# A change to a kernel

A Trainium2 kernel in raw Bass. Each change is traced through the code before it is run; then its result is given, and at the end why.

## The inputs

From the reference program:

~~~python
kernel_name = 'mk_adaln_d2_jaxref_r8_4f40ed'
~~~

The reference program's inputs, by name, type and shape:

~~~text
L0_attn_x: float32 [16, 512, 128]
L0_attn_w_attn: float32 [128, 384]
L0_attn_w_proj: float32 [128, 128]
L0_ffn_W_r: float32 [128, 128]
L0_ffn_W_k: float32 [128, 128]
L0_ffn_W_v: float32 [128, 128]
L0_ffn_mu_r: float32 [128]
L0_ffn_mu_k: float32 [128]
L0_c: float32 [16, 128]
L0_wmod: float32 [128, 768]
L1_attn_Wq: float32 [128, 128]
L1_attn_Wk: float32 [128, 128]
L1_attn_Wv: float32 [128, 128]
L1_attn_Wg: float32 [128, 128]
L1_attn_Wo: float32 [128, 128]
L1_attn_gn_w: float32 [128]
L1_attn_gn_b: float32 [128]
L1_ffn_Wqkv: float32 [384, 128]
L1_ffn_bqkv: float32 [384]
L1_ffn_Wo: float32 [128, 128]
L1_ffn_bo: float32 [128]
L1_ffn_g1: float32 [128]
L1_ffn_be1: float32 [128]
L1_ffn_g2: float32 [128]
L1_ffn_be2: float32 [128]
L1_ffn_Wg: float32 [8, 128]
L1_ffn_W1: float32 [8, 128, 512]
L1_ffn_b1: float32 [8, 512]
L1_ffn_W2: float32 [8, 512, 128]
L1_ffn_b2: float32 [8, 128]
L1_c: float32 [16, 128]
L1_wmod: float32 [128, 768]
~~~

## The kernel

This version passes the check below. Parts that the changes do not touch are left out, as marked.

~~~python
from contextlib import ExitStack
import concourse.bass as bass
from concourse import mybir
F32 = mybir.dt.float32
I32 = mybir.dt.int32
U32 = mybir.dt.uint32
ALU = mybir.AluOpType
ACT = mybir.ActivationFunctionType
AX = mybir.AxisListType
B, T, C = 16, 512, 128
P = 128
TPB = T // P
NT = B * TPB
# ... lines 14 to 18 left out
E, DF = 8, 512
FC = DF // P
SLOTS = 71
CAP = B * T + P
TO, RS, MR, XO, GO = P, P + 1, P + 2, P + 3, 2 * P + 3
ROW = 3 * P + 3
NEG = -2.0 ** 100
PE_ = P + E
ds = bass.ds
# ... lines 28 to 36 left out
        sb = lambda n, s, d=F32: ctx.enter_context(nc.sbuf_tensor(n, s, d))
        sem = lambda n: ctx.enter_context(nc.semaphore(n))
# ... lines 39 to 164 left out
                def link(ins):
                    count[0] += 1
                    ins.then_inc(chain, 1)
                    v.wait_ge(chain, count[0])
# ... lines 169 to 203 left out
def finish_stats_vector(v, K, var_ready, std_ready, rstd_ready, part=0, n=slice(0, NT)):
# ... lines 205 to 219 left out
def finish_stats_scalar(act, K, var_ready, std_ready, rstd_ready, part=0, n=slice(0, NT)):
# ... lines 221 to 226 left out
def attention(nc, A, K, layer):
# ... lines 228 to 231 left out
    K.cleared = sorted(nc.released_uncleared_semaphores)
    with ExitStack() as ctx:
        sb = lambda n, s, d=F32: ctx.enter_context(nc.sbuf_tensor(f"a{layer}_{n}", s, d))
        sem = lambda n: ctx.enter_context(nc.semaphore(f"a{layer}_{n}"))
        pb = lambda n: ctx.enter_context(nc.psum_tensor(f"a{layer}_{n}", [P, 512], F32))
        pS = [pb(f"pS{c}") for c in range(3)]
        pR, pT, pQ, pI, pO = pb("pR"), pb("pT"), pb("pQ"), pb("pI"), pb("pO")
# ... lines 239 to 244 left out
        R = sb("R", [P, H, J])
# ... lines 246 to 265 left out
        half_done, tab_in = sem("half_done"), sem("tab_in")
        xn_ready, xn_T, hT_ready = sem("xn_ready"), sem("xn_T"), sem("hT_ready")
        qkv_ps, v_ready, e_ready, qk_ready = sem("qkv_ps"), sem("v_ready"), sem("e_ready"), sem("qk_ready")
        ones_set, relu_done = sem("ones_set"), sem("relu_done")
# ... lines 270 to 281 left out
        def tile(t, n):
            return t[:, ds(n, 1), :].rearrange("p a f -> p (a f)")
# ... lines 284 to 510 left out
        def pe_batch(pe, b, last=False, first=False):
# ... lines 512 to 531 left out
        def act_batch(act, b, half, last=False, more=True):
# ... lines 533 to 554 left out
        def vec_batch(v, b, last=False):
            for t in range(TPB):
                before, out, done = near(b, t, -1), near(b, t, -3), near(b, t, -4)
# ... lines 558 to 579 left out
        def pool_batch(pool, b, half, last=False):
# ... lines 581 to 589 left out
        with nc.Block() as block:
# ... lines 591 to 686 left out
            def _(sp):
                if layer == 0:
# ... lines 689 to 696 left out
                    sp.dma_start(K.w1[:, :, DF + FC:], A["L1_ffn_b2"].rearrange("(a e) f -> a e f", a=1)
                                 .to_broadcast([P, E, P])).then_inc(tab_in, 16)
                    sp.wait_ge(tab_in, 10 * 16)
                if layer == 1:
                    by_batch = A["xs"].rearrange("(t p b) f -> b p t f", p=P, t=TPB)
                    by_group = A["xs"].rearrange("(g n p) f -> g p n f", p=P, n=4)
                    with sp.Fori(0, B - 1) as b:
                        sp.wait_ge(x_done, 4 * b + 4)
                        sp.dma_start(by_batch[ds(b, 1), :, :, :].rearrange("o p t f -> (o p) t f"),
                                     K.X[:, ds(4 * b, 4), :]).then_inc(x_out, 16)
                    for t in range(TPB):
                        sp.wait_ge(x_done, 4 * (B - 1) + t + 1)
                        sp.dma_start(by_batch[B - 1, :, t, :], K.X[:, 4 * (B - 1) + t, :]).then_inc(x_out, 16)
                        if t == 0:
                            sp.wait_ge(x_out, 16 * B)
                            for g in range(4):
                                sp.dma_start(K.X[:, 4 * g:4 * g + 4, :], by_group[g]).then_inc(x_back, 16)
# ... lines 714 to 716 left out
def token_shift_ffn(nc, A, K):
    with ExitStack() as ctx:
        sb = lambda n, s, d=F32: ctx.enter_context(nc.sbuf_tensor(f"f_{n}", s, d))
        sem = lambda n: ctx.enter_context(nc.semaphore(f"f_{n}"))
        pb = lambda n: [ctx.enter_context(nc.psum_tensor(f"f_{n}{i}", [P, 512], F32)) for i in range(2)]
        pT, pK, pR, pV = pb("pT"), pb("pK"), pb("pR"), pb("pV")
# ... lines 723 to 740 left out
        def act_normalise(act, b):
            for t in range(TPB):
                wait(act, xn_T, 4 * b - 3 + t)
                act.activation(xn[:, t, :], K.X[:, ds(4 * b + t, 1), :].rearrange("p a f -> p (a f)"), ACT.Identity,
                               bias=K.nmr[:, ds(4 * b + t, 1)], scale=K.rstd[:, ds(4 * b + t, 1)]).then_inc(xn_ready, 1)
        def act_h(act, b, p):
            act.wait_ge(xn_T, 4 * b + 4)
            wait(act, xr_ready, b - 1)
            act.activation(h[:, p, 1:T + 1], pT[p][:, :], ACT.Identity, bias=K.mod[:, SB0, ds(b, 1)],
                           scale=K.mod[:, CB0, ds(b, 1)]).then_inc(h_ready, 1)
        def pe_h(pe, b, p):
            for t in range(TPB):
# ... lines 753 to 755 left out
                pe.transpose(pT[p][:, t * P:(t + 1) * P], xn[:, t, :], K.ident[:, :]).then_inc(xn_T, 1)
        def pool_diff(pool, b, p):
            pool.wait_ge(h_ready, b + 1)
            wait(pool, xr_ready, b - 1)
            pool.tensor_tensor(d[:, p, :], h[:, p, 1:T + 1], h[:, p, 0:T], ALU.subtract).then_inc(d_ready, 1)
        def vec_mix(v, b, p):
            v.wait_ge(d_ready, b + 1)
            wait(v, k_ps, b - 1)
            v.scalar_tensor_tensor(out=xk[:, p, :], in0=d[:, p, :], scalar=K.cols[:, MU_K:MU_K + 1],
                                   in1=h[:, p, 0:T], op0=ALU.mult, op1=ALU.add).then_inc(xk_ready, 1)
            wait(v, r_ps, b - 1)
            v.scalar_tensor_tensor(out=xr[:, p, :], in0=d[:, p, :], scalar=K.cols[:, MU_R:MU_R + 1],
                                   in1=h[:, p, 0:T], op0=ALU.mult, op1=ALU.add).then_inc(xr_ready, 1)
# ... lines 769 to 797 left out
        def vec_gate(v, b, p):
# ... lines 799 to 801 left out
            v.tensor_tensor(vm[:, p, :], pV[p][:, :], sg[:, p, :], ALU.mult).then_inc(vm_ready, 1)
# ... lines 803 to 809 left out
        def pe_rows(pe):
            pe.wait_ge(prep_set, 2)
            for e in range(E):
                at = 32 * (e % 4)
# ... lines 814 to 834 left out
        def vec_columns(v):
# ... lines 836 to 841 left out
            for i, to in enumerate((BQ, BK)):
                v.tensor_tensor(K.cols[:, to:to + 1], K.cols[:, to:to + 1], bias_ps[i][:, 0:1], ALU.subtract).then_inc(prep_done, 1)
            v.tensor_scalar(K.cols[:, BVO:BVO + 1], bias_ps[2][:, 0:1], -1.0, None, ALU.mult).then_inc(prep_done, 1)
# ... lines 845 to 857 left out
        def there(b):
            return not isinstance(b, int) or 0 <= b < B
# ... lines 860 to 877 left out
        def vec_step(v, s, p):
            if there(s + 1):
                vec_mix(v, s + 1, 1 - p)
            if there(s - 1):
                vec_gate(v, s - 1, 1 - p)
            if there(s - 2):
                vec_stats(v, s - 2)
            if there(s - 1):
                vec_residual(v, s - 1, 1 - p)
# ... lines 887 to 889 left out
        def run(e, step, between=None):
            step(e, 0, 0)
            if between:
                between(e)
            step(e, 1, 1)
            with e.Fori(1, B // 2 - 2) as i:
                step(e, 2 * i, 0)
                step(e, 2 * i + 1, 1)
            for s in range(B - 4, B + 1):
                step(e, s, s % 2)
        with nc.Block() as block:
# ... lines 901 to 927 left out
            def _(pool):
                pool.tensor_copy(be1[:, :], K.cols[:, BE1:BE1 + 1].to_broadcast([P, P])).then_inc(prep_set, 1)
                pool.tensor_scalar(wg1[:, :], K.wg8[:, :], K.cols[:, G1:G1 + 1], None, ALU.mult).then_inc(prep_set, 1)
                b2 = K.w1[:, :, DF + FC:]
                pool.wait_ge(rstd_ready, 2)
                pool.tensor_tensor(b2, b2, K.rows[:, 1, :].unsqueeze(1).to_broadcast([P, E, P]), ALU.add).then_inc(b2_done, 1)
# ... lines 934 to 942 left out
def attend_and_route(nc, A, K, slot_row, expert, out):
    G = NT // 4
    left = sorted(set(nc.released_uncleared_semaphores) - set(K.cleared))
    UG, RG, VG = 7, 6, 5
    with ExitStack() as ctx:
        sb = lambda n, s, d=F32: ctx.enter_context(nc.sbuf_tensor(f"m_{n}", s, d))
        sem = lambda n: ctx.enter_context(nc.semaphore(f"m_{n}"))
        pb = lambda n: ctx.enter_context(nc.psum_tensor(f"m_{n}", [P, 512], F32))
        pT, pq, pk, pS, pO = (pb(n) for n in ("pT", "pq", "pk", "pS", "pO"))
# ... lines 952 to 961 left out
        U, S = sb("U", [P, 4 * UG, P]), sb("S", [P, 4 * RG, ROW])
# ... lines 963 to 970 left out
        x_in = [sem(f"x_in{g}") for g in range(G)]
# ... lines 972 to 980 left out
        before, ones, steps = (sb(n, [P, P]) for n in ("before", "ones", "steps"))
        tie, caps, ids = sb("tie", [P, E]), sb("caps", [P, E]), sb("ids", [P, NT])
        c8, ubn = K.c8, sb("ubn", [P, 4, 6])
        uln, umv, pick, raw = sb("uln", [P, 8]), sb("umv", [P, 16, 2]), sb("pick", [P, 8, E]), sb("raw", [P, 16, E])
        gb = sb("gb", [P, P])
        best, posf = sb("best", [P, 8]), sb("posf", [P, 8])
# ... lines 987 to 995 stand in the diff
        ln_ready, uln_ready = sem("ln"), sem("uln")
        chain, hot_ready, pos_ps, pos_read, dest_ready = (sem("chain"), sem("hot_ready"), sem("pos_ps"), sem("pos_read"),
# ... lines 998 to 1004 stand in the diff
        over = lambda row: row.unsqueeze(1).to_broadcast([P, 4, P])
        by_e = lambda t, n: t.unsqueeze(2).to_broadcast([P, n, E])
        ring = lambda g: slice(4 * (g % RG), 4 * (g % RG) + 4)
        pair = lambda r: span(r, RG)
# ... lines 1009 to 1018 left out
        def vec_x_var(v, part, n):
            mean0, m20, mean1, m21 = (K.bn[:, n, i] for i in (1, 2, 4, 5))
            v.tensor_tensor(K.diff[:, n], mean0, mean1, ALU.subtract).then_inc(var_ready, 1)
            v.tensor_tensor(K.var[:, n], m20, m21, ALU.add).then_inc(var_ready, 1)
            v.wait_ge(var_ready, 5 * part + 2)
            v.scalar_tensor_tensor(out=K.std[:, n], in0=K.diff[:, n], scalar=P / 4.0, in1=K.diff[:, n],
                                   op0=ALU.mult, op1=ALU.mult).then_inc(var_ready, 1)
# ... lines 1026 to 1028 left out
        def vec_x_offset(v, part, n):
            v.wait_ge(std_ready, part + 1)
            v.wait_ge(var_ready, 5 * part + 5)
            v.scalar_tensor_tensor(out=K.nmr[:, n], in0=K.diff[:, n], scalar=-0.5, in1=K.rstd[:, n],
                                   op0=ALU.mult, op1=ALU.mult).then_inc(rstd_ready, 1)
        def act_xn(act, g):
            wait(act, h1_ready, g)
            wait(act, rstd_ready, sum(1 for _, lo, hi in PARTS.values() if g >= lo))
            for t in range(4):
                act.activation(xn[:, t, :], K.X[:, ds(4 * g + t, 1), :].rearrange("p a f -> p (a f)"), ACT.Identity,
                               bias=K.nmr[:, ds(4 * g + t, 1)], scale=K.rstd[:, ds(4 * g + t, 1)]).then_inc(xn_ready, 1)
        def pool_scale(pool, g):
# ... lines 1041 to 1043 left out
            pool.tensor_tensor(U[:, held(g), :], xn[:, :, :], over(K.tab[:, 1, :]), ALU.mult).then_inc(h1_ready, 1)
# ... lines 1045 to 1058 left out
        def act_hT(act, g):
            act.wait_ge(h_T, g + 1)
            wait(act, v_ps, g)
            act.activation(hT[:, :], pT[:, :], ACT.Copy).then_inc(hT_ready, 1)
        def pe_qk(pe, g):
            pe.wait_ge(hT_ready, g + 1)
            wait(pe, q_ready, g)
            pe.matmul(pq[:, :], K.W[:, W_FQ, :], hT[:, :], start=True, stop=True).then_inc(q_ps, 1)
            wait(pe, kc_ready, g)
            pe.matmul(pk[:, :], K.W[:, W_FK, :], hT[:, :], start=True, stop=True).then_inc(k_ps, 1)
# ... lines 1069 to 1076 left out
        def act_q(act, g):
            act.wait_ge(q_ps, g + 1)
            wait(act, s_ps, g - 1)
            act.activation(qT[:, g % 2, :], pq[:, :], ACT.Identity, bias=K.cols[:, BQ:BQ + 1]).then_inc(q_ready, 1)
        def act_k(act, g):
# ... lines 1082 to 1084 left out
            act.activation(kc[:, g % 2, :], pk[:, :], ACT.Identity, bias=K.cols[:, BK:BK + 1]).then_inc(kc_ready, 1)
# ... lines 1086 to 1091 left out
        def act_v(act, g):
# ... lines 1093 to 1095 left out
            act.activation(v_[:, g % VG, :, :], pv, ACT.Copy).then_inc(v_ready, 1)
        def pe_scores(pe, g):
# ... lines 1098 to 1100 left out
            wait(pe, hot_ready, (g - 3) // 2)
# ... lines 1102 to 1105 left out
            for t in range(4):
                for c in range(4):
                    at = t * P + 32 * c
# ... lines 1109 to 1112 left out
        def vec_max(v, g):
            v.wait_ge(s_ps, g + 1)
            v.tensor_reduce(mx[:, :], pS[:, :].rearrange("p (a s) -> p a s", s=32), AX.X, ALU.max).then_inc(mx_ready, 1)
        def vec_shift(v, g):
            v.wait_ge(mx_ready, g + 1)
            wait(v, ex_ready, g)
            v.tensor_tensor(sm[:, :, :], pS[:, :].rearrange("p (a s) -> p a s", s=32),
                            mx[:, :].unsqueeze(2).to_broadcast([P, 16, 32]), ALU.subtract).then_inc(sm_ready, 1)
        def act_exp(act, g):
            act.wait_ge(sm_ready, g + 1)
            wait(act, pn_ready, g)
            act.activation(flat(ex), flat(sm), ACT.Exp, scale=float(FD) ** -0.5).then_inc(ex_ready, 1)
        def vec_total(v, g):
            v.wait_ge(ex_ready, g + 1)
            wait(v, rc_ready, g)
            v.tensor_reduce(sm_sum[:, :], ex[:, :, :], AX.X, ALU.add).then_inc(sum_ready, 1)
        def vec_reciprocal(v, g):
# ... lines 1130 to 1132 left out
            wait(v, hot_ready, (g - 2) // 2)
            v.reciprocal(rc, sm_sum[:, :]).then_inc(rc_ready, 1)
        def vec_probs(v, g):
            v.wait_ge(rc_ready, g + 1)
            wait(v, pc_ready, g)
            v.tensor_tensor(pn[:, :, :], ex[:, :, :], rc.unsqueeze(2).to_broadcast([P, 16, 32]),
                            ALU.mult).then_inc(pn_ready, 1)
# ... lines 1140 to 1151 left out
        def pe_values(pe, g):
# ... lines 1153 to 1155 left out
            for t in range(4):
                for hd in range(FH):
                    at = t * P + 32 * hd
# ... lines 1159 to 1162 left out
        def act_o(act, g):
            act.wait_ge(o_ps, g + 1)
            wait(act, w_ps, g)
            act.activation(oT[:, :], pO[:, :], ACT.Identity, bias=K.cols[:, BVO:BVO + 1]).then_inc(oT_ready, 1)
        def pe_out(pe, g):
            pe.wait_ge(oT_ready, g + 1)
            pe.wait_ge(v_ready, min(g + 4, G))
# ... lines 1170 to 1174 left out
        def vec_u(v, g):
            v.wait_ge(w_ps, g + 1)
            v.wait_ge(h_ready, g + 1)
            if g >= RG:
                v.wait_ge(rows_out[g % RG], 64 * (g // RG))
            v.tensor_tensor(S[:, ring(g), 0:P], pU[:, :, 0:P], U[:, held(g), :], ALU.add).then_inc(u_ready, 1)
        def vec_logits(v, g):
            v.wait_ge(w_ps, g + 1)
            v.wait_ge(v_ready, g + 1)
            wait(v, hot_ready, g // 2 - 1)
            v.tensor_tensor(raw[:, 4 * (g % 4):4 * (g % 4) + 4, :], pU[:, :, P:], v_[:, g % VG, :, P:], ALU.add)\
             .then_inc(lg_ready, 1)
        def vec_stats(v, g):
            v.wait_ge(u_ready, g + 1)
# ... lines 1189 to 1201 stand in the diff
            wait(act, rstd_done, r)
            act.activation(uln[:, 0:n], umv[:, half(r), 1], ACT.Ln, bias=K.eps[:, 0:1]).then_inc(uln_ready, 1)
            act.wait_ge(uln_ready, r + 1)
            act.activation(S[:, pair(r), RS], uln[:, 0:n], ACT.Exp, scale=-0.5).then_inc(rstd_done, 1)
        def vec_choose(v, link, r):
            n = tiles(r)
            ties = tie[:, :].unsqueeze(1).to_broadcast([P, n, E])
# ... lines 1209 to 1212 left out
            v.wait_ge(sm_ready, min(2 * r + 5, G))
            if r == G // 2 - 1:
                link(v.memset(hot[:, :, 5:9], 0.0))
            v.scalar_tensor_tensor(out=S[:, pair(r), MR], in0=umv[:, half(r), 0], scalar=-1.0, in1=S[:, pair(r), RS],
                                   op0=ALU.mult, op1=ALU.mult).then_inc(mr_done, 1)
# ... lines 1218 to 1224 left out
            v.tensor_tensor_scan(upto[:, :, :].rearrange("p e n -> p (e n)"), reset[:, :, :].rearrange("p e n -> p (e n)"),
                                 hot[:, :, :].rearrange("p e n -> p (e n)"), 0.0, ALU.mult, ALU.add).then_inc(hot_ready, 1)
        def pe_rank(pe, r):
            pe.wait_ge(hot_ready, r + 1)
            wait(pe, pos_read, r)
            if r == 0:
                pe.wait_ge(tab_in, 5 * 16)
                pe.wait_ge(ones_set, 1)
            pe.matmul(pos, before[:, :], hot[:, :, 1:9], start=True, stop=False)
            pe.matmul(pos, ones[:, :], upto[:, :, 0:8], start=False, stop=True).then_inc(pos_ps, 1)
        def vec_dest(v, link, r):
            n, at = tiles(r), 4 * (groups(r)[0] % 2)
            v.wait_ge(pos_ps, r + 1)
            wait(v, hot_ready, r + 1)
            v.tensor_tensor(pick[:, 0:n, :], pos[:, :, 0:n].rearrange("p e n -> p n e"),
                            hot[:, :, 1:1 + n].rearrange("p e n -> p n e"), ALU.mult).then_inc(pos_read, 1)
            v.wait_ge(pos_read, r + 1)
            link(v.tensor_reduce(posf[:, 0:n], pick[:, 0:n, :], AX.X, ALU.add))
            for g in groups(r):
                if g >= 4:
                    v.wait_ge(rows_out[(g - 4) % RG], 64 * ((g - 4) // RG + 1))
# ... lines 1246 to 1254 stand in the diff
                pool.wait_ge(place_done, g + 1)
                pool.wait_ge(rstd_done, unit(g) + 1)
                pool.wait_ge(mr_done, unit(g) + 1)
                pool.wait_ge(u_ready, g + 1)
                pool.wait_ge(xb_in[g % RG], 16 * (g // RG + 1))
                pool.wait_ge(gate_in[g % RG], 16)
            at = 4 * (g % 2) + t
# ... lines 1262 to 1267 stand in the diff
            return 0 <= g < G
        def pe_step(pe, s):
            if there(s):
                pe_scores(pe, s)
# ... lines 1272 to 1280 left out
            if even(s - 4) and s < G:
# ... lines 1282 to 1284 left out
        def act_step(act, s):
# ... lines 1286 to 1294 left out
            if s == G - 1 or s == G:
                act_rstd(act, s - 9)
            if there(s - 1):
                act_o(act, s - 1)
            if there(s + 3):
# ... lines 1300 to 1305 stand in the diff
                act_rstd(act, s - 9)
            if 0 <= s < E:
# ... lines 1308 to 1316 stand in the diff
                    v.wait_ge(x_in[g], 16)
                for n in range(4 * g, 4 * g + 4):
                    tile_stats(v, K, K.X, n, stats)
        def vec_step(v, s, link):
            if there(s - 2):
                vec_u(v, s - 2)
                vec_logits(v, s - 2)
                vec_stats(v, s - 2)
            if even(s - 5) and s < G:
                vec_dest(v, link, (s - 5) // 2)
            if there(s):
                vec_max(v, s)
                vec_shift(v, s)
            if there(s - 2):
                vec_var(v, s - 2)
            x_stats(v, s)
            if s in PARTS:
                v.wait_ge(stats, 4 * (PARTS[s][2] - 2))
                vec_x_var(v, *part_of(s))
            if even(s - 4) and s < G:
                vec_choose(v, link, (s - 4) // 2)
            if there(s):
                vec_total(v, s)
                vec_reciprocal(v, s)
                vec_probs(v, s)
                vec_transpose(v, s)
            if s in PARTS:
                vec_x_offset(v, *part_of(s))
            if s == G or s == G + 1:
                vec_dest(v, link, s - 10)
            if G - 1 <= s <= G + 1:
                vec_choose(v, link, s - 9)
            if s == G + 1:
                vec_dest(v, link, s - 9)
        def pool_step(pool, s):
            if s >= G - 4:
                if there(s - 5):
                    pool_row(pool, s - 5, 0)
                pool.wait_ge(s_ps, min(s + 1, G))
                if there(s + 3):
                    pool_xb(pool, s + 3)
                if there(s - 5):
                    pool_row(pool, s - 5, 1)
                    pool.wait_ge(o_ps, min(s, G))
                    pool_row(pool, s - 5, 2)
                    pool.wait_ge(w_ps, min(s, G - 1))
# ... lines 1363 to 1380 left out
        def run(e, step, before={}):
            for s in range(-4, G + 5):
                if s in before:
                    before[s]()
                step(e, s)
        slots_ready = sem("slots_ready")
        bank = [rows_ps[:, 512 * i:512 * i + 512] for i in range(3)]
        expert_pool, expert_sp, expert_pe, expert_act, expert_vec = experts(
            nc, ctx, A, K, [pT, pq, pk, pO, pS, bank[2], bank[1], bank[0]], S, slot_row, expert, out)
        with nc.Block() as block:
            @block.sync
            def _(sp):
                xs = A["xs"].rearrange("(g n p) f -> g p n f", p=P, n=4)
                for g in range(4, G):
                    sp.dma_start(K.X[:, 4 * g:4 * g + 4, :], xs[g]).then_inc(x_in[g], 16)
                sp.dma_start(before[:, :], A["k_before"]).then_inc(tab_in, 16)
                sp.dma_start(caps[:, :], A["k_caps"]).then_inc(tab_in, 16)
                sp.dma_start(steps[:, :], A["k_steps"]).then_inc(tab_in, 16)
                sp.dma_start(tie[:, :], A["k_tie"]).then_inc(tab_in, 16)
                sp.dma_start(ids[:, :], A["k_ids"]).then_inc(tab_in, 16)
                def sp_xb(sp, g):
                    sp.wait_ge(xb_ready, g + 1)
                    if g >= RG:
                        sp.wait_ge(rows_out[g % RG], 64 * (g // RG))
                    sp.dma_start(S[:, ring(g), XO:GO], K.X[:, 4 * g:4 * g + 4, :]).then_inc(xb_in[g % RG], 16)
                def sp_step(sp, s):
                    if there(s + 2):
                        sp_kx(sp, s + 2)
                    if there(s - 2):
                        sp_xb(sp, s - 2)
# ... lines 1411 to 1419 stand in the diff
                for i in range(RG):
                    sp.wait_ge(rows_out[i], 64 * ((G - 1 - i) // RG + 1))
                expert_sp(sp)
            @block.tensor
            def _(pe):
                run(pe, pe_step)
                pe.wait_ge(pos_read, 9)
                pe.matmul(sums, ones[:, :], upto[:, :, 8], start=True, stop=True).then_inc(sum_ps, 1)
                for ready, n in ((hT_ready, G), (q_ready, G), (kc_ready, G), (oT_ready, G), (u_ready, G), (lg_ready, G),
                                 (hot_ready, G // 2 + 1), (slots_ready, 2)):
                    pe.wait_ge(ready, n)
                expert_pe(pe)
            @block.scalar
# ... lines 1433 to 1441 stand in the diff
                act.wait_ge(scaled, E)
                expert_act(act)
            @block.vector
            def _(v):
                count = [0]
                def link(ins):
                    count[0] += 1
                    ins.then_inc(chain, 1)
                    v.wait_ge(chain, count[0])
                v.tensor_tensor(gb[:, :], K.rows[:, 3, :], K.tab[:, 2, :], ALU.mult).then_inc(gate_done, 1)
                def set_tables():
                    v.wait_ge(tab_in, 5 * 16)
# ... lines 1454 to 1470 stand in the diff
                link(v.tensor_scalar(fill_t[:, :], fill_i[:, :], 7, 7, ALU.logical_shift_right, ALU.logical_shift_left))
                link(v.tensor_copy(fill, fill_t[:, :]))
                link(v.tensor_tensor_scan(ends, ones[:, 0:E], fill, 0.0, ALU.mult, ALU.add))
                link(v.tensor_scalar(spare, fill, -1.0, float(CAP), ALU.mult, ALU.add))
                link(v.tensor_tensor(beyond, ends.unsqueeze(1).to_broadcast([P, SLOTS, E]),
                                     steps[:, 0:SLOTS].unsqueeze(2).to_broadcast([P, SLOTS, E]), ALU.is_le))
# ... lines 1477 to 1486 stand in the diff
            @block.gpsimd
            def _(pool):
                pool.tensor_copy(mask[:, :], K.mask[:, :]).then_inc(mask_ready, 1)
                pool.memset(ones[:, :], 1.0).then_inc(ones_set, 1)
                clear_semaphores(pool, left)
                run(pool, pool_step)
                expert_pool(pool)
def experts(nc, ctx, A, K, banks, yl, slot_row, expert, out):
    ROWS = 20
    with ExitStack():
        sb = lambda n, s, d=F32: ctx.enter_context(nc.sbuf_tensor(f"x_{n}", s, d))
        sem = lambda n: ctx.enter_context(nc.semaphore(f"x_{n}"))
        pT, pA, pB, pZ = (banks[2 * i:2 * i + 2] for i in range(4))
        keys, probs = (t[:, :, :, :].rearrange("p i h n -> p (i h n)") for t in (K.kx, K.ax))
        part = lambda t, at, n, w: t[:, at:at + n * w].rearrange("p (n w) -> p n w", w=w)
        W1 = DF + FC + P
        w1, hT, yT = part(keys, 0, 4, W1), part(keys, 4 * W1, 2, DF), part(keys, 4 * W1 + 2 * DF, 2, P)
        yn, o, yb, u, tm = (part(probs, at * P, n, P) for at, n in ((0, 6), (6, 4), (10, 4), (14, 8), (22, 2)))
        place = sb("place", [P, SLOTS], U32)
        bn, mv = sb("bn", [P, 4, 6]), sb("mv", [P, 2, 4, 2])
        sd, rs = sb("sd", [P, 4]), sb("rs", [P, 2, 4])
        yg_ready, yn_ready, place_ready = sem("yg_ready"), sem("yn_ready"), sem("place_ready")
        y_in, z_out = [sem(f"y_in{s}") for s in range(ROWS)], [sem(f"z_out{s}") for s in range(4)]
        y_T, yT_ready, w1_ready, h_ps, h_act, h_vec, z_ps = (
            sem(n) for n in ("y_T", "yT_ready", "w1_ready", "h_ps", "h_act", "h_vec", "z_ps"))
        yb_ready, u_ready, bn_ready, mv_ready, sd_ready, rs_ready, tm_ready, o_ready = (
            sem(n) for n in ("yb_ready", "u_ready", "bn_ready", "mv_ready", "sd_ready", "rs_ready", "tm_ready", "o_ready"))
        half = FC // 2 * P
        token_rows = out.rearrange("b t f -> (b t) f")
        def load_expert(e, j):
            return e.value_load(expert[0:1, j:j + 1], min_val=0, max_val=E - 1)
# ... lines 1518 to 1524 stand in the diff
                sp.wait_ge(place_ready, (j - ROWS) // 4 + 1)
            sp.dma_start(yl[:, j % ROWS, :], A["ys"][ds(at, P), :]).then_inc(y_in[j % ROWS], 16)
        def act_yn(act, j):
            y_arrived(act, j)
            wait(act, y_T, j - 5)
            wait(act, yg_ready, j - 5)
            r = j % ROWS
            act.activation(yn[:, j % 6, :], yl[:, r, 0:P], ACT.Identity, bias=yl[:, r, MR:MR + 1],
                           scale=yl[:, r, RS:RS + 1]).then_inc(yn_ready, 1)
        def pe_T(pe, j):
            pe.wait_ge(yn_ready, j + 1)
            wait(pe, yT_ready, j - 1)
            pe.transpose(pT[j % 2][:, 0:P], yn[:, j % 6, :], K.ident[:, :]).then_inc(y_T, 1)
        def act_yT(act, j):
            act.wait_ge(y_T, j + 1)
            wait(act, h_ps, j - 1)
            act.activation(yT[:, j % 2, :], pT[j % 2][:, 0:P], ACT.Copy).then_inc(yT_ready, 1)
# ... lines 1542 to 1548 left out
        def vec_yg(v, j):
            v.wait_ge(yn_ready, j + 1)
            wait(v, u_ready, j - 3)
            v.tensor_tensor(yb[:, j % 4, :], yn[:, j % 6, :], K.rows[:, 0, :], ALU.mult).then_inc(yg_ready, 1)
        def vec_yb(v, j):
            v.wait_ge(yg_ready, j + 1)
# ... lines 1555 to 1596 left out
        def vec_mv(v, r):
            v.wait_ge(bn_ready, min(4 * r + 4, SLOTS))
# ... lines 1599 to 1602 left out
        def act_sd(act, r):
            act.wait_ge(mv_ready, min(4 * r + 4, SLOTS))
# ... lines 1605 to 1610 left out
        def vec_tm(v, j):
            r, s = j // 4, j % 4
            v.wait_ge(mv_ready, min(4 * r + 4, SLOTS))
            y_arrived(v, j)
            wait(v, o_ready, j - 1)
            v.scalar_tensor_tensor(out=tm[:, j % 2, :], in0=u[:, j % 8, :], scalar=mv[:, r % 2, s, 0:1],
                                   in1=yl[:, j % ROWS, GO:], op0=ALU.subtract, op1=ALU.mult).then_inc(tm_ready, 1)
        def vec_o(v, j):
# ... lines 1619 to 1622 left out
                v.wait_ge(z_out[s], 16 * r)
            v.scalar_tensor_tensor(out=o[:, s, :], in0=tm[:, j % 2, :], scalar=rs[:, r % 2, s:s + 1],
                                   in1=yl[:, j % ROWS, XO:GO], op0=ALU.mult, op1=ALU.add).then_inc(o_ready, 1)
        def pool_places(pool, r):
            n, at = min(4, SLOTS - 4 * r), 4 * r % ROWS
            for j in range(4 * r, 4 * r + n):
                y_arrived(pool, j)
            pool.tensor_copy(place[:, 4 * r:4 * r + n], yl[:, at:at + n, TO]).then_inc(place_ready, 1)
        def pool_scatter(pool, j):
            pool.wait_ge(o_ready, j + 1)
            pool.wait_ge(place_ready, j // 4 + 1)
            pool.indirect_dma_start(out=token_rows, out_offset=bass.IndirectOffsetOnAxis(ap=place[:, j:j + 1], axis=0),
                                    in_=o[:, j % 4, :], in_offset=None, bounds_check=B * T - 1, oob_is_err=False)\
                .then_inc(z_out[j % 4], 16)
        def run_pool(pool):
            pool_places(pool, 0)
            for j in range(SLOTS):
                if j % 4 == 0 and j + 4 < SLOTS:
                    pool_places(pool, j // 4 + 1)
                pool_scatter(pool, j)
            for s in range(4):
                pool.wait_ge(z_out[s], 16 * ((SLOTS + 3 - s) // 4))
        def run_sp(sp):
            for j in range(SLOTS):
                sp_rows(sp, j)
        def run_pe(pe):
# ... lines 1649 to 1651 left out
            for j in range(SLOTS):
                e = load_expert(pe, j)
                if j + 2 < SLOTS:
                    pe_T(pe, j + 2)
                if j + 1 < SLOTS:
                    pe_h(pe, j + 1)
                pe_z(pe, j, e)
# ... lines 1659 to 1669 stand in the diff
                if j + 4 < SLOTS:
                    act_yn(act, j + 4)
                if j + 1 < SLOTS:
                    act_h(act, j + 1)
                if j + 3 < SLOTS:
# ... lines 1675 to 1677 left out
            act_sd(act, (SLOTS - 1) // 4)
        def run_v(v):
# ... lines 1680 to 1682 left out
            for j in range(SLOTS):
# ... lines 1684 to 1697 left out
            vec_mv(v, (SLOTS - 1) // 4)
            vec_rs(v, (SLOTS - 1) // 4)
            for j in range(SLOTS - 4, SLOTS):
# ... lines 1701 to 1703 left out
def constants():
    import numpy as np
    k = {}
    i = np.arange(P)
# ... lines 1708 to 1714 stand in the diff
    k["k_steps"] = np.tile(P * np.arange(P, dtype=np.float32)[None, :], (P, 1))
    k["k_centre"] = (np.eye(P) - (i[:, None] // D == i[None, :] // D) / D).astype(np.float32)
    k["k_blk"] = np.repeat((i[:, None] // D == np.arange(H)[None, :]).astype(np.float32), 9, axis=1)
    inv = (np.float32(1.0) / np.float32(10000.0) ** (np.arange(0, D, 2, dtype=np.float32) / np.float32(D))).astype(np.float32)
    freqs = (np.arange(T, dtype=np.float32)[:, None] * inv[None, :]).astype(np.float32)
    emb = np.concatenate([freqs, freqs], axis=-1)
    cos, sin = np.cos(emb).astype(np.float64), np.sin(emb).astype(np.float64)
    sin[:, :D // 2] *= -1.0
    gam = 1.0 - 2.0 ** (-5.0 - np.arange(H))
    t = np.arange(T)[:, None, None]
# ... lines 1725 to 1742 left out
def build(nc, A, out):
    K = Kept()
    with ExitStack() as ctx:
        sb = lambda n, s, d=F32: ctx.enter_context(nc.sbuf_tensor(n, s, d))
        sem = lambda n: ctx.enter_context(nc.semaphore(n))
        K.X = sb("X", [P, NT, P])
        K.bn, K.diff, K.var, K.std = sb("bn", [P, NT, 6]), sb("diff", [P, NT]), sb("var", [P, NT]), sb("std", [P, NT])
        K.rstd, K.nmr, K.eps = sb("rstd", [P, NT]), sb("nmr", [P, NT]), sb("eps", [P, 1])
        K.ident, K.utri = sb("ident", [P, P]), sb("utri", [P, P])
        K.W = sb("W", [P, 11, P])
        K.wg8, K.cols, K.mod, K.tab = sb("wg8", [P, E]), sb("cols", [P, 10]), sb("mod", [P, 6, B]), sb("tab", [P, 3, P])
        K.gw = sb("gw", [P, P])
        K.bo, K.rows, K.mask = sb("bo", [P, P]), sb("rows", [P, 4, P]), sb("mask", [2, P + 32])
        K.kx, K.ax = sb("kx", [P, 2, FH, 4 * P]), sb("ax", [P, 2, 4, 4 * P])
        K.wv, K.wo, K.c8 = sb("wv", [P, PE_]), sb("wo", [P, PE_]), sb("c8", [P, E])
        K.w1, K.w2 = sb("w1", [P, E, DF + FC + P]), sb("w2", [P, E, FC, P])
        K.x_in = [sem(f"x_in{g}") for g in range(4)]
# ... lines 1760 to 1769 left out
        slot_row, expert = sb("slot_row", [P, SLOTS], I32), sb("expert", [P, SLOTS], I32)
# ... lines 1771 to 1777 left out
def kernel(**inputs):
    import numpy as np
# ... lines 1780 to 1782 left out
    arrays, A = {}, {}
    for name in _INS:
        a = np.ascontiguousarray(inputs[name])
        arrays[f"in_{name}_dram"] = a
        A[name] = nc.dram_tensor(f"in_{name}_dram", a.shape, mybir.dt.from_np(a.dtype), kind="ExternalInput").ap()
    for name, a in constants().items():
# ... lines 1789 to 1795 stand in the diff
    return r.results[0]["out_0_dram"]
~~~

## The check

Each version is built for the chip and then run in the instruction-level simulator with its race detector on. The run must end, and the outputs must be finite and agree with the reference within bounds. A version can fail by a data race, a semaphore race, a deadlock, NaN or inf, wrong values, a read of memory that it has not written, or a refusal by the build. The simulator fills memory that was never written with NaN and refuses most reads of bytes that still belong to an earlier tile.

## Change 1, to the kernel above

~~~diff
--- before.py
+++ after.py
@@ -987,9 +987,10 @@
         hot, upto, reset = (sb(n, [P, E, 9]) for n in ("hot", "upto", "reset"))
         dest = sb("dest", [P, 2, 8], U32)
         filled, count_, fill, ends, spare = (K.X[:, 7, E * i:E * i + E] for i in range(5))
-        fill_i, fill_t, pad_at = (sb(n, [P, E], I32) for n in ("fill_i", "fill_t", "pad_at"))
+        fill_i, fill_t = (sb(n, [P, E], I32) for n in ("fill_i", "fill_t"))
         beyond = K.X[:, 0:5, :].rearrange("p a f -> p (a f)")[:, 0:SLOTS * E].rearrange("p (j e) -> p j e", e=E)
-        pad = K.X[:, 8:12, :].rearrange("p a f -> p (a f)")[:, 0:ROW]
+        more, last = K.X[:, 8:13, :].rearrange("p a f -> p (a f)")[:, 0:SLOTS * E].rearrange("p (j e) -> p j e", e=E), K.X[:, 13, 0:SLOTS]
+        growth = sb("growth", [P, E])
         expf, jump = K.X[:, 5, 0:SLOTS], K.X[:, 6, 0:SLOTS]
         scaled = sem("scaled")
         tab_in = sem("tab_in")
@@ -998,7 +999,7 @@
                                                           sem("dest_ready"))
         var_done, place_done, rstd_done, mr_done, sum_ps = (sem("var_done"), sem("place_done"), sem("rstd_done"),
                                                             sem("mr_done"), sem("sum_ps"))
-        ones_set, pads_out, pads_ready = sem("ones_set"), sem("pads_out"), sem("pads_ready")
+        ones_set, pads_out = sem("ones_set"), sem("pads_out")
         gate_in = [sem(f"gate_in{i}") for i in range(RG)]
         xb_in, rows_out = [sem(f"xb_in{i}") for i in range(RG)], [sem(f"rows_out{i}") for i in range(RG)]
         flat = lambda t: t[:, :, :].rearrange("p a b -> p (a b)")
@@ -1189,13 +1190,18 @@
             wait(v, var_done, 4 * g)
             for t in range(4):
                 v.bn_stats(ubn[:, t, :], S[:, 4 * (g % RG) + t, 0:P]).then_inc(bn_done, 1)
-            v.tensor_copy(S[:, ring(g), TO], ids[:, 4 * g:4 * g + 4]).then_inc(place_done, 1)
         def vec_var(v, g):
             v.wait_ge(bn_done, 4 * g + 4)
             wait(v, uln_ready, g // 2 - 1)
             wait(v, mr_done, g // 2 - 1)
             for t in range(4):
                 v.bn_aggr(umv[:, 4 * (g % 4) + t, :], ubn[:, t, :]).then_inc(var_done, 1)
+        def act_places(act, g):
+            if g == 0:
+                act.wait_ge(tab_in, 5 * 16)
+            if g >= RG:
+                act.wait_ge(rows_out[g % RG], 64 * (g // RG))
+            act.activation(S[:, ring(g), TO], ids[:, 4 * g:4 * g + 4], ACT.Copy).then_inc(place_done, 1)
         def act_rstd(act, r):
             n = tiles(r)
             act.wait_ge(var_done, 4 * groups(r)[-1] + 4)
@@ -1246,9 +1252,6 @@
             v.tensor_copy(dest[:, groups(r)[0] // 2 % 2, at:at + n], posf[:, 0:n]).then_inc(dest_ready, 1)
             if r < G // 2:
                 link(v.tensor_copy(hot[:, :, 0], upto[:, :, 8]))
-        def write_pad(q, e):
-            at = q.value_load(pad_at[0:1, e:e + 1], min_val=0, max_val=E * CAP - P)
-            q.dma_start(A["ys"][ds(at, P), :], pad).then_inc(pads_out, 16)
         def pool_row(pool, g, t):
             if t == 0:
                 pool.wait_ge(dest_ready, unit(g) + 1)
@@ -1262,6 +1265,9 @@
             pool.indirect_dma_start(out=A["ys"], out_offset=bass.IndirectOffsetOnAxis(ap=dest[:, g // 2 % 2, at:at + 1], axis=0),
                                     in_=S[:, 4 * (g % RG) + t, :], in_offset=None, bounds_check=E * CAP - 1, oob_is_err=False)\
                 .then_inc(rows_out[g % RG], 16)
+        def act_pad(act, i):
+            at = i * CAP if i < E else E * CAP + P * (i - E + 1)
+            act.dma_start(A["ys"][at:at + P, :], A["k_pad"]).then_inc(pads_out, 16)
         def act_scale_w1(act, e):
             act.activation(K.w1[:, e, 0:DF], K.w1[:, e, 0:DF], ACT.Identity, scale=K.cols[:, G1:G1 + 1]).then_inc(scaled, 1)
         def there(g):
@@ -1300,6 +1306,8 @@
                 act_hT(act, s + 3)
             if s in PARTS:
                 act_stats(act, *part_of(s))
+            if there(s - 2):
+                act_places(act, s - 2)
             if even(s - 3) and s < G - 1:
                 act_rstd(act, (s - 3) // 2)
             if s == G + 1:
@@ -1308,9 +1316,8 @@
                 act_scale_w1(act, s)
             if 0 <= s < RG:
                 act.dma_start(S[:, ring(s), GO:], K.gw[:, :].unsqueeze(1).to_broadcast([P, 4, P])).then_inc(gate_in[s], 16)
-            if 0 <= s - RG < SLOTS - NT:
-                at = E * CAP + P * (s - RG)
-                act.dma_start(A["ys"][at:at + P, :], A["k_pad"]).then_inc(pads_out, 16)
+            if 0 <= s + 4 < E + SLOTS - NT:
+                act_pad(act, s + 4)
         def x_stats(v, s):
             for g in x_groups.get(s, []):
                 if g >= 4:
@@ -1411,9 +1418,6 @@
                     if there(s):
                         sp_ax(sp, s)
                 run(sp, sp_step)
-                sp.wait_ge(pads_ready, 3)
-                for e in range(0, E, 2):
-                    write_pad(sp, e)
                 sp.wait_ge(pads_out, 16 * (E + SLOTS - NT))
                 sp.wait_ge(tab_in, 5 * 16)
                 sp.wait_ge(slots_ready, 2)
@@ -1433,9 +1437,6 @@
             def _(act):
                 act.preload_act_table_set("natural_log_exp_and_others")
                 run(act, act_step)
-                act.wait_ge(pads_ready, 3)
-                for e in range(1, E, 2):
-                    write_pad(act, e)
                 act.wait_ge(s_ps, G)
                 act.wait_ge(o_ps, G)
                 act.wait_ge(slots_ready, 2)
@@ -1454,17 +1455,11 @@
                     link(v.memset(reset[:, :, :], 1.0))
                     link(v.memset(reset[:, :, 0:1], 0.0))
                     link(v.tensor_copy(hot[:, :, 0], caps[:, :]))
-                def after_step(k):
-                    for g in range(3):
-                        v.wait_ge(xb_in[g], 16)
-                    v.memset(pad, 0.0).then_inc(pads_ready, 1)
-                    v.wait_ge(pads_ready, 1)
-                    v.memset(pad[:, TO:TO + 1], float(B * T)).then_inc(pads_ready, 1)
-                run(v, lambda v, s: vec_step(v, s, link),
-                    before={0: set_tables, 12: lambda: after_step(12)})
+                    link(v.memset(growth[:, E - 1:E], float(2 * E * CAP)))
+                run(v, lambda v, s: vec_step(v, s, link), before={0: set_tables})
                 v.wait_ge(sum_ps, 1)
                 link(v.tensor_copy(filled, sums))
-                v.tensor_copy(pad_at[:, :], filled).then_inc(pads_ready, 1)
+                link(v.tensor_tensor(growth[:, 0:E - 1], filled[:, 1:E], filled[:, 0:E - 1], ALU.subtract))
                 link(v.scalar_tensor_tensor(out=count_, in0=caps[:, :], scalar=-float(P), in1=filled,
                                             op0=ALU.mult, op1=ALU.add))
                 link(v.tensor_scalar(fill_i[:, :], count_, float(P - 1), None, ALU.add))
@@ -1477,10 +1472,15 @@
                 link(v.tensor_reduce(expf, beyond, AX.X, ALU.add))
                 link(v.tensor_scalar(expf, expf, float(E - 1), None, ALU.min))
                 v.tensor_copy(expert[:, :], expf).then_inc(slots_ready, 1)
+                link(v.tensor_tensor(more, beyond, growth[:, :].unsqueeze(1).to_broadcast([P, SLOTS, E]), ALU.mult))
+                link(v.tensor_reduce(last, more, AX.X, ALU.add))
+                link(v.tensor_scalar(last, last, filled[:, 0:1], float(-P), ALU.add, ALU.add))
                 link(v.tensor_tensor(beyond, beyond, spare.unsqueeze(1).to_broadcast([P, SLOTS, E]),
                                      ALU.mult))
                 link(v.tensor_reduce(jump, beyond, AX.X, ALU.add))
-                v.tensor_tensor(slot_row[:, :], jump, steps[:, 0:SLOTS], ALU.add).then_inc(slots_ready, 1)
+                link(v.scalar_tensor_tensor(out=jump, in0=jump, scalar=float(P), in1=steps[:, 0:SLOTS], op0=ALU.add,
+                                            op1=ALU.add))
+                v.tensor_tensor(slot_row[:, :], jump, last, ALU.min).then_inc(slots_ready, 1)
                 v.wait_ge(s_ps, G)
                 v.wait_ge(o_ps, G)
                 expert_vec(v)
@@ -1518,7 +1518,7 @@
         def y_arrived(e, j):
             e.wait_ge(y_in[j % ROWS], 16 * (j // ROWS + 1))
         def sp_rows(sp, j):
-            at = sp.value_load(slot_row[0:1, j:j + 1], min_val=0, max_val=E * CAP + P * (SLOTS - NT - 1))
+            at = sp.value_load(slot_row[0:1, j:j + 1], min_val=0, max_val=E * CAP + P * (SLOTS - NT))
             wait(sp, yn_ready, j - ROWS + 1)
             wait(sp, o_ready, j - ROWS + 1)
             if j >= ROWS:
@@ -1659,11 +1659,13 @@
         def run_act(act):
             for j in range(3):
                 act_w1(act, j)
-            for j in range(4):
-                act_yn(act, j)
+            act_yn(act, 0)
             act_yT(act, 0)
+            act_yn(act, 1)
             act_yT(act, 1)
             act_h(act, 0)
+            act_yn(act, 2)
+            act_yn(act, 3)
             for j in range(SLOTS):
                 if j + 2 < SLOTS:
                     act_yT(act, j + 2)
@@ -1708,7 +1710,7 @@
     k["k_ident"] = np.eye(P, dtype=np.float32)
     k["k_utri"] = (i[:, None] <= i[None, :]).astype(np.float32)
     k["k_before"] = (i[:, None] < i[None, :]).astype(np.float32)
-    k["k_caps"] = np.tile((CAP // P * np.arange(E, dtype=np.float32))[None, :], (P, 1))
+    k["k_caps"] = np.tile((CAP // P * np.arange(E, dtype=np.float32) + 1)[None, :], (P, 1))
     k["k_pad"] = np.zeros((P, ROW), np.float32)
     k["k_pad"][:, TO] = B * T
     k["k_mean"] = (np.eye(P) - 1.0 / P).astype(np.float32)
@@ -1789,7 +1791,7 @@
         arrays[f"in_{name}_dram"] = a
         A[name] = nc.dram_tensor(f"in_{name}_dram", a.shape, mybir.dt.from_np(a.dtype), kind="ExternalInput").ap()
     A["xs"] = nc.dram_tensor("xs", (B * T, C), F32, kind="Internal").ap()
-    A["ys"] = nc.dram_tensor("ys", (E * CAP + (SLOTS - NT) * P, ROW), F32, kind="Internal").ap()
+    A["ys"] = nc.dram_tensor("ys", (E * CAP + (SLOTS - NT + 1) * P, ROW), F32, kind="Internal").ap()
     out = nc.dram_tensor("out_0_dram", (B, T, C), F32, kind="ExternalOutput").ap()
     build(nc, A, out)
     r = _run(nc, [arrays], core_ids=[0])
~~~

### Trace

1. Diff in order.
- Names: `pad_at`, `pad` and `pads_ready` go. `more` (K.X tiles 8..12), `last` (K.X tile 13) and `growth` [P,8] come.
- `vec_stats` loses the TO-column write. `act_places` does it on ScalarE, incrementing `place_done`.
- `write_pad` goes. `act_pad` writes 15 static `k_pad` blocks, one per act step from s=-4 to 10.
- The vector queue's `after_step`, with waits `xb_in[0..2] >= 16`, goes. `growth[:,7]` is memset in `set_tables`.
- The tail computes `growth`, `more`, `last`, adds P to `jump` and takes a minimum into `slot_row`.
- `sp_rows` max_val, `ys` rows and `k_caps` each move by one block.
- `run_act` reorders its prologue.

2. Constants. P=128, B*T=8192, CAP=8320, CAP//P=65, E*CAP=66560, NT=64, SLOTS=71, G=16. `k_caps` becomes 65e+1. Column 0 of `hot` holds caps on every partition, and the ones-matmul sums 128 of them, so expert e's first row is now e*8320+128. With all 8192 tokens on expert 7 its end is 58240+128+8192=66560, exactly E*CAP, so `bounds_check=E * CAP - 1` still admits every row. `count_` subtracts 128*caps from `filled`, so it remains the plain count.

3. Is `slot_row` right? `fill` is the count rounded up to 128, and `beyond[j,e]` is ends[e] <= 128j. For expert e, `jump` was e*8320 minus earlier fills. With +128 and `steps`, slot k of that expert gives e*8320+128+128k. `last` sums growth over passed experts, adds filled[0] and -128, giving filled[e]-128 = e*8320+count. Take count 300: slots at offsets 128, 256, min(384,300)=300. Rows 300..427 end exactly at 128+300. Count 256: offsets 128 and 256, and last=256; full blocks are not moved. Count 50: min(128,50)=50, rows 50..177; 50..127 lie in the pad block at e*8320. An empty expert has equal ends, so both growth terms are added together. Correct.

4. Unused slots. Past the last expert, growth[7]=133120 makes `last` large, so `jump` wins: 66560+128+128*(j-used). used is at least 64, so j-used is at most 6 and the address at most 66560+896, which equals the new max_val 66560+128*7. `ys` has 66560+1024 rows, so the last block fits. `act_pad` for i=8..14 writes 66560+128*(1..7), covering them all. The block at 66560 itself is unwritten and never addressed. All sums stay below 2^24, exact in fp32.

5. Pads complete? `0 <= s + 4 < 15` issues i=0..14, incrementing `pads_out` by 240. The sync wait is 16*(8+7)=240 and comes before `expert_sp`. Pad blocks at i*8320..+127 touch no destination, since routed rows begin 128 later. The pad write and the scatters are disjoint.

6. New K.X users. 71*8=568 elements fit in 5*128=640, and `last` takes 71 of tile 13. Tiles 8..13 belong to groups 2 and 3, which `sp_xb` reads by DMA. The explicit `xb_in` waits went; what orders them now? `vec_u` for g=6..11 waits `rows_out[g % RG]` at 64, covering groups 0..5. Those rows were issued by `pool_row` after `pool.wait_ge(xb_in[g % RG], 16 * (g // RG + 1))`. Hence when the tail runs, XO reads of groups 0..5 have landed, and also tiles 0..7 are covered. Normalisation reads precede u through the matmul chain.

7. Tail hazards on the vector queue. A same-engine read after write is not safe by order alone on VectorE. `filled`, `growth`, `more`, `last` and `jump` are each produced under `link`, which waits `chain`. `beyond` is overwritten only after `more` was linked. `expert`'s unlinked copy reads `expf` in tile 5, which nothing later writes. `growth[:,7]` is linked at set_tables. The scalar `filled[:, 0:1]` is fp32 [P,1], legal beside an immediate. All of these operands sit in SBUF.

8. `act_places`. At act step 2, g=0 waits `tab_in` 80, which is all five loads, so `ids` is there. g=6 at step 8 waits rows_out[0]>=64; g=12 at step 14 waits 128; g=15 at step 17 waits rows_out[3]>=128, rows of g=9. Columns TO, RS, MR and 0:P are disjoint bytes. Only ScalarE now increments `place_done`, and the pool waits for g+1 before the DMA reads the row.

9. Could those waits close a cycle? Rows of g=0 issue at pool step 5 and need dest unit 0 (vector step 5), rstd r=0 (act step 3), place_done 1 (act step 2). Act blocks only at step 8, after `act_hT` of that step. For g=9, pool step 14 needs dest unit 4 (vector step 13) and rstd r=4 (act step 11); act blocks at step 17. The printed late-step pool waits are s_ps 15, o_ps 14 and w_ps 14 at s=14, all fed by act steps before 17. No cycle appears; `vec_u` holds the same waits at the same steps.

10. Prologue reorder. `act_yT(0)` waits y_T 1, and `pe_T(0)` needs only yn_ready 1. `act_yT(1)` needs yn_ready 2. `act_h(0)` needs the first hidden product, which needs yT and w1. PE's loop begins with `pe_T(pe, j + 2)`, so tile 2 need not precede it. The bodies of `pe_h`, `act_h` and the three-line PE prologue are left out; the printed dependencies give no path from h(0) to yn(2).

11. The clamp makes the last block of an expert repeat rows of the preceding block. In step 3's case, offsets 256..383 and 300..427 share 84 rows. `pool_scatter` for both writes the same token rows of `out`. Is the pair ordered? `vec_o` waits only for the scatter four slots back, through `z_out[j%4]`; neighbours may be in flight together, and one queue does not order DMA writes. Each destination is unique within one DMA. Both write the same token's result, computed from the same row with the same expert, so either order leaves the same bytes. Whether the race detector resolves data-dependent destinations of two scatters is not shown. This remains the one open item.

12. Weighing. Addresses, pad counts, bounds and orders close. The riskiest new access is the overlapping scatter into `out`: values are harmless, but it could be reported as a data race. The riskiest on-chip access, `more` over K.X groups 2 and 3, is closed by `v.wait_ge(rows_out[g % RG], 64 * (g // RG))`. The forecast is a pass, with the duplicate DRAM write as the main doubt.

Verdict before the run: it passes the check (chance of passing: 72 in 100).

### Result

The version failed with a data race.

~~~text
RaceCondition: Single-core race (core 0)
WRITE(out_0_dram) without proper synchronization with prior op WRITE(out_0_dram) that updates x_z_out2 to 32, but this WRITE only waited on x_z_out2 >= 16 since its last clear or decrement (8 increments before that are not counted). Both are SDMA packets (numbered per (queue, engine) ring, over the whole run, in the order their producers registered them): prior is packet #70 on SWDGE queue 0 (qPoolDynamic) engine 11; current is packet #71 on SWDGE queue 0 (qPoolDynamic) engine 0: different SDMA engines of one queue, and nothing but a waited semaphore orders packets across engines. Remedy: wait [cut]
Prior Instruction I-17809 :  PL DMACopy out=[dt.float32@out_0_dram_set:[[128, 8192], [1, 128]]] in=[dt.float32@ax_set+1024:[[4096, 128], [1, 128]], dt.uint32@x_place_set+6:[[71, 128], [1, 1]], R[Pool_val_8191_17807]] queue=qPoolDynamic mode=Copy oob_is_err=False cce_op=AluOpType.bypass single_packet=False ant_dge_precooked=False  update:S[x_z_out2]+=16
Current Instruction I-17814 :  PL DMACopy out=[dt.float32@out_0_dram_set:[[128, 8192], [1, 128]]] in=[dt.float32@ax_set+1152:[[4096, 128], [1, 128]], dt.uint32@x_place_set+7:[[71, 128], [1, 1]], R[Pool_val_8191_17812]] queue=qPoolDynamic mode=Copy oob_is_err=False cce_op=AluOpType.bypass single_packet=False ant_dge_precooked=False  update:S[x_z_out3]+=16
~~~

## Trying a fix

Step 11 found it: slots 6 and 7 overlap, so `pool_scatter` writes shared `out` rows through I-17809 (`x_z_out2` to 32) and I-17814, which had only >= 16. The scatter of j must await j-1's full count. The remedy text is cut.

~~~diff
--- before.py
+++ after.py
@@ -1632,4 +1632,6 @@
             pool.wait_ge(o_ready, j + 1)
             pool.wait_ge(place_ready, j // 4 + 1)
+            if j > 0:
+                pool.wait_ge(z_out[(j - 1) % 4], 16 * ((j - 1) // 4 + 1))
             pool.indirect_dma_start(out=token_rows, out_offset=bass.IndirectOffsetOnAxis(ap=place[:, j:j + 1], axis=0),
                                     in_=o[:, j % 4, :], in_offset=None, bounds_check=B * T - 1, oob_is_err=False)\
~~~

Slot 7 now waits `z_out[2]` at 32, exactly the missing count. Every scatter follows the one before it, so all writes to `out` form a chain. The pool queue waits only on scatters it already issued, so no cycle arises, and later increments follow each wait. The on-chip tail already ran. Values in overlapped rows should agree; a later slot could still expose a hidden fault. Chance of passing: 88 in 100.

The patched version passed the check.

The pass confirms that slot 7 needed slot 6's completed scatter, and that no second fault shows; it was not run on a chip. The wait cures the race but adds more order than needed: two unclamped blocks of one expert, and blocks of different experts, write disjoint token rows, yet they also wait. It gives up all overlap between scatters. The clamp stays whole, and the shared `ys` rows are only read, so no other printed place needs mending.

## Why change 1 failed

The Trainium skill's DMA page says that one queue does not order writes across engines; only the first DMA's full count does. Before the change, an expert's blocks advanced by whole 128-row steps, so neighbouring scatters named disjoint token rows and the wait four slots back sufficed.

On a chip (not run), both writes carry the same token's result from the same row and expert, so either order leaves a valid value. By the code, only the checker objects.

The trace in hindsight. Step 11 reached the exact fault and then discounted it, because "either order leaves the same bytes". It left open whether the detector resolves the destinations. Equal values were no defence: the check asks for a waited semaphore between the writes.

The open question could be answered from the printed code. The kernel before the change also kept neighbouring scatters in flight into the same `token_rows`, and it passed. Its real token rows were disjoint. A detector that ignored the index values would likely have refused that kernel too.

Step 12 therefore ranked a near-certain failure as a doubt: any expert with more than 128 tokens and a count not divisible by 128 produces the overlap. The patched version keeps that overlap and passes with one wait between neighbours. The slot arithmetic in steps 3 and 4 and the pad count in step 5 hold on recount.

To carry over. When a change clamps block starts so that neighbouring blocks overlap, follow the repeated rows to every scatter and find the completion wait between the two writes; equal values do not satisfy a race check on unordered DMA writes.
